# A change to a kernel

A Trainium2 kernel in Tile for eight cores. Each change is traced through the code before it is run; then its result is given, and at the end why.

## The inputs

From the reference program:

~~~python
kernel_name = 'mk_xattn_ffn_d1_seqx_r2_276421'
~~~

The reference program's inputs, by name, type and shape, before any split over the cores:

~~~text
x: bfloat16 [8, 1024, 512]
ctx_1024: bfloat16 [8, 1024, 512]
L0_xattn_Wq: bfloat16 [512, 512]
L0_xattn_bq: bfloat16 [512]
L0_xattn_Wk: bfloat16 [512, 512]
L0_xattn_bk: bfloat16 [512]
L0_xattn_Wv: bfloat16 [512, 512]
L0_xattn_bv: bfloat16 [512]
L0_xattn_Wo: bfloat16 [512, 512]
L0_xattn_bo: bfloat16 [512]
L0_ffn_expert_sel: bfloat16 [16, 512]
L0_ffn_keys: bfloat16 [16, 512, 128]
L0_ffn_values: bfloat16 [16, 128, 512]
L0_ffn_route_scale: bfloat16 [1]
~~~

## The kernel

This version passes the check below.

~~~python
import contextlib
import math
from concourse import bass, mybir
from concourse.libnrt import (PhysicalAddress, get_dma_mask_from_physical, logical_to_physical_core_id)
BF = mybir.dt.bfloat16
F32 = mybir.dt.float32
ALU = mybir.AluOpType
ACTF = mybir.ActivationFunctionType
ENG = mybir.EngineType
def input_shard_spec():
    return {}
def kernel(tc, ins, outs):
    nc = tc.nc
    out = outs[0]
    NB, NH, HD = 8, 16, 32
    SC = 1.0 / math.sqrt(HD)
    xall = ins["x"].rearrange("r (b p) d -> r p b d", p=128)
    call = ins["ctx_1024"].rearrange("r (b p) d -> r p b d", p=128)
    def xv(lo, hi, r):
        return xall[bass.ds(r, 1), :, lo:hi, :].rearrange("r p b d -> p (r b) d")
    def cv(lo, hi, r):
        return call[bass.ds(r, 1), :, lo:hi, :].rearrange("r p b d -> p (r b) d")
    wv = {n: ins["L0_xattn_W" + n].rearrange("(c p) m -> p c m", p=128) for n in "qkvo"}
    keysv = ins["L0_ffn_keys"].rearrange("e (c p) h -> p e c h", p=128)
    valsv = ins["L0_ffn_values"].rearrange("e p d -> p e d")
    pieces = [(b, 0, 512) for b in range(6)] + [(b, u, 256) for b in (6, 7) for u in (0, 256)]
    NP = len(pieces)
    stage = [nc.dram_tensor(f"stage{k}", [7, 128, w], BF) for k, (_, _, w) in enumerate(pieces)]
    stage.append(nc.dram_tensor("stagef", [7, 128, 1], F32))
    FULL = 128.0 * 128.0
    gdr = [nc.dram_tensor(f"gdr{c}", [16, 256], BF) for c in range(4)]
    with contextlib.ExitStack() as es:
        cst = es.enter_context(tc.sbuf_pool(name="cst", bufs=1))
        wk = es.enter_context(tc.sbuf_pool(name="wk", bufs=2))
        ps = es.enter_context(tc.psum_pool(name="ps", bufs=1))
        def k4(shape, name):
            return wk.tile(shape, BF, name=name, tag="k4", bufs=9)
        XT = cst.tile([128, NB, 512], BF, name="XT")
        xt = [XT[:, i, :] for i in range(NB)]
        xb = [cst.tile([128, 512], F32, name=f"xb{i}") for i in range(NB)]
        ctxt = [k4([128, 4, 512], f"ctx{i}") for i in range(2)]
        W = {n: k4([128, 4, 512], f"W{n}") for n in "kqv"}
        W["o"] = cst.tile([128, 4, 512], BF, name="Wo")
        keys = cst.tile([128, 16, 4, 128], BF, name="keys")
        vals = cst.tile([128, 16, 512], BF, name="vals")
        brow = cst.tile([8, 128], BF, name="brow")
        bo_bc = cst.tile([128, 512], BF, name="bo_bc")
        bv_bc = cst.tile([128, 512], BF, name="bv_bc")
        rs_bf = cst.tile([128, 1], BF, name="rs_bf")
        sel = cst.tile([16, 512], BF, name="sel")
        regions = contextlib.ExitStack()
        regions.enter_context(tc.manual_schedule(engines={ENG.PE, ENG.Activation, ENG.DVE, ENG.Pool, ENG.SP}))
        for arm in tc.SwitchCoreId([ENG.SP], n=128):
            r = arm.logical % 8
            nc.sync.dma_start(out=XT[:, 0:2], in_=xall[r, :, 0:2, :])
            nc.sync.dma_start(out=ctxt[0][:, 0:2], in_=call[r, :, 0:2, :])
        nc.scalar.dma_start(out=brow[4:8, :], in_=ins["L0_xattn_bk"].rearrange("(c p) -> c p", p=128))
        nc.scalar.dma_start(out=brow[0:4, :], in_=ins["L0_xattn_bq"].rearrange("(c p) -> c p", p=128))
        nc.sync.dma_start(out=W["k"][:], in_=wv["k"])
        nc.sync.dma_start(out=W["q"][:], in_=wv["q"])
        pid = nc.sync.partition_id()
        ident = cst.tile([128, 128], BF, name="ident")
        nc.gpsimd.memset(ident[:], 1.0)
        nc.gpsimd.affine_select(out=ident[:], in_=ident[:], pattern=[[-1, 128]], compare_op=ALU.is_equal, fill=0.0, base=0, channel_multiplier=1)
        nhalf = cst.tile([128, 1], F32, name="nhalf")
        nc.gpsimd.memset(nhalf[:], -0.5)
        nc.sync.dma_start(out=XT[:, 2:4], in_=xv(2, 4, pid))
        nc.sync.dma_start(out=ctxt[0][:, 2:4], in_=cv(2, 4, pid))
        nc.sync.dma_start(out=W["v"][:], in_=wv["v"])
        nc.sync.dma_start(out=XT[:, 4:8], in_=xv(4, 8, pid))
        nc.gpsimd.dma_start(out=bv_bc[:], in_=ins["L0_xattn_bv"][:].partition_broadcast(128))
        nc.gpsimd.dma_start(out=bo_bc[:], in_=ins["L0_xattn_bo"][:].partition_broadcast(128))
        nc.gpsimd.dma_start(out=sel[:], in_=ins["L0_ffn_expert_sel"][:, :])
        nc.gpsimd.dma_start(out=rs_bf[:], in_=ins["L0_ffn_route_scale"][:].partition_broadcast(128))
        nc.sync.dma_start(out=W["o"][:], in_=wv["o"])
        nc.sync.dma_start(out=ctxt[1][:], in_=cv(4, 8, pid))
        for q in range(2):
            nc.sync.dma_start(out=keys[:, 8 * q:8 * q + 8], in_=keysv[:, 8 * q:8 * q + 8])
        for q in range(2):
            nc.sync.dma_start(out=vals[:, 8 * q:8 * q + 8], in_=valsv[:, 8 * q:8 * q + 8])
        def fp(shape, dt=F32, name="f"):
            return ps.tile(shape, dt, name=name, tag="F", bufs=3)
        ap_ = fp
        Vt = [cst.tile([128, NH, HD + 1], BF, name=f"V{j}") for j in range(NB)]
        for j in range(NB):
            nc.gpsimd.memset(Vt[j][:, :, HD:HD + 1], 1.0)
        QT = [cst.tile([128, 1024], BF, name=f"QT{m}") for m in range(4)]
        KT = [cst.tile([128, 1024], BF, name=f"KT{m}") for m in range(4)]
        slow = []
        clock = [0]
        def chain(*items):
            t = clock[0]
            for d, fn in items:
                t += d
                slow.append((t, fn))
        poolq = []
        def pooled(d, fn):
            poolq.append((clock[0] + d, fn))
        def P(force=False):
            k = 0
            while k < len(poolq):
                if force or poolq[k][0] <= clock[0]:
                    poolq.pop(k)[1]()
                else:
                    k += 1
        def S(n):
            P()
            k = 0
            while n and k < len(slow):
                if slow[k][0] <= clock[0]:
                    slow.pop(k)[1]()
                    n -= 1
                else:
                    k += 1
        def drain(test):
            while not test():
                clock[0] += 1
                S(1)
        xns = {}
        def ln(key, src):
            st = wk.tile([128, 6], F32, name="st", bufs=6)
            mv = wk.tile([128, 2], F32, name="mv", bufs=6)
            rstd = wk.tile([128, 1], F32, name="rstd", bufs=6)
            def apply():
                xn = wk.tile([128, 512], BF, name="xn", bufs=5)
                nc.vector.tensor_scalar(out=xn[:], in0=src, scalar1=mv[:, 0:1], scalar2=rstd[:], op0=ALU.subtract, op1=ALU.mult)
                xns[key] = xn
            def power():
                nc.gpsimd.tensor_tensor(out=rstd[:], in0=rstd[:], in1=nhalf[:], op=ALU.pow)
            def eps():
                nc.vector.tensor_scalar(out=rstd[:], in0=mv[:, 1:2], scalar1=1e-5, scalar2=None, op0=ALU.add)
                power()
            chain((0, lambda: nc.vector.bn_stats(out=st[:], in_=src)),
                  (1, lambda: nc.vector.bn_aggr(out=mv[:], in_=st[:])),
                  (1, eps),
                  (4, apply))
        def ln_pair(i, d=0):
            st = wk.tile([128, 2, 6], F32, name="st2", bufs=3)
            mv = wk.tile([128, 2, 2], F32, name="mv2", bufs=3)
            rstd = wk.tile([128, 2, 1], F32, name="rstd2", bufs=3)
            def stats(u):
                nc.vector.bn_stats(out=st[:, u, :], in_=xt[i + u])
            def aggr(u):
                nc.vector.bn_aggr(out=mv[:, u, :], in_=st[:, u, :])
            def eps():
                nc.vector.tensor_scalar(out=rstd[:], in0=mv[:, :, 1:2], scalar1=1e-5, scalar2=None, op0=ALU.add)
                nc.gpsimd.tensor_tensor(out=rstd[:], in0=rstd[:], in1=nhalf[:].unsqueeze(1).to_broadcast([128, 2, 1]), op=ALU.pow)
            def apply(u):
                xn = wk.tile([128, 512], BF, name="xn", bufs=5)
                nc.vector.tensor_scalar(out=xn[:], in0=xt[i + u], scalar1=mv[:, u, 0:1], scalar2=rstd[:, u, :], op0=ALU.subtract, op1=ALU.mult)
                xns["x", i + u] = xn
            def fin():
                eps()
                for u in range(2):
                    lazy["x", i + u] = lambda u=u: apply(u)
            def early():
                for u in range(2):
                    if ("x", i + u) in lazy:
                        lazy.pop(("x", i + u))()
            ops = [lambda: stats(0), lambda: stats(1), lambda: aggr(0), lambda: aggr(1), fin]
            if d:
                chain(*((d if k == 0 else 0, o) for k, o in enumerate(ops)), (3, early))
            else:
                for o in ops:
                    o()
                chain((1, early))
        lazy = {}
        def xn_get(key):
            if key[0] == "x":
                drain(lambda: key in lazy or key in xns)
            if key in lazy:
                lazy.pop(key)()
            drain(lambda: key in xns)
            return xns.pop(key)
        def transp4(pt, src):
            for c in range(4):
                nc.tensor.transpose(pt[:, c, :], src[:, 128 * c:128 * c + 128], ident[:])
        bT = cst.tile([128, 8], F32, name="bT")
        def unit_tr(dst, src, eng):
            pt = fp([128, 4, 128], BF, "pt")
            transp4(pt, src)
            if eng == "a":
                return lambda: nc.scalar.copy(out=dst, in_=pt[:])
            return lambda: nc.vector.tensor_copy(out=dst, in_=pt[:])
        def unit_kq(T, w, bcol, src, q, m2, eng):
            p = fp([128, 2, 256])
            for u in range(2):
                m = 2 * m2 + u
                for c in range(4):
                    nc.tensor.matmul(p[:, u, :], W[w][:, c, 128 * m:128 * m + 128], src[:, c, :], start=(c == 0), stop=(c == 3))
            def ev():
                for u in range(2):
                    m = 2 * m2 + u
                    dst = T[m][:, 256 * q:256 * q + 256]
                    if eng == "a":
                        nc.scalar.activation(out=dst, in_=p[:, u, :], func=ACTF.Identity, bias=bT[:, bcol + m:bcol + m + 1])
                    else:
                        nc.vector.tensor_scalar(out=dst, in0=p[:, u, :], scalar1=bT[:, bcol + m:bcol + m + 1], scalar2=None, op0=ALU.add)
            return ev
        def unit_v(j):
            cT, b = cTq[j // 2], j % 2
            p = fp([128, 512])
            for c in range(4):
                nc.tensor.matmul(p[:], cT[:, c, 128 * b:128 * b + 128], W["v"][:, c, :], start=(c == 0), stop=(c == 3))
            return lambda: nc.vector.tensor_tensor(out=Vt[j][:, :, 0:HD], in0=p[:].rearrange("p (h d) -> p h d", d=HD), in1=bv_bc[:].rearrange("p (h d) -> p h d", d=HD), op=ALU.add)
        queue = []
        pend = []
        later = []
        def flush():
            while pend:
                pend.pop(0)()
        def F(n=1):
            for _ in range(n):
                clock[0] += 1
                if queue:
                    fn, dl = queue.pop(0)
                    if dl < 99:
                        flush()
                    ev = fn()
                    ls = list(later)
                    later.clear()
                    flush()
                    for f in ls:
                        f()
                    if ev is not None:
                        pend.append(ev)
                else:
                    flush()
                S(2)
        cTq = {}
        xTq = {}
        def tr_c(i, eng):
            if i % 2 == 0:
                cTq[i // 2] = wk.tile([128, 4, 256], BF, name="cT", bufs=3)
            return unit_tr(cTq[i // 2][:, :, 128 * (i % 2):128 * (i % 2) + 128], ctxt[i // 4][:, i % 4, :], eng)
        def tr_x(i, eng):
            if i % 2 == 0:
                xTq[i // 2] = wk.tile([128, 4, 256], BF, name="xT", bufs=2)
            return unit_tr(xTq[i // 2][:, :, 128 * (i % 2):128 * (i % 2) + 128], xn_get(("x", i)), eng)
        def put(fn, dl=99):
            queue.append((fn, dl))
        zero = cst.tile([128, 512], BF, name="zero")
        nc.vector.memset(zero[:], 0.0)
        dps = ps.tile([128, 8, HD + 1], F32, name="dps", tag="O", bufs=1)
        def warm(n):
            for _ in range(n):
                nc.tensor.matmul(dps[:].rearrange("p a b -> p (a b)"), zero[:, 0:128], zero[:, 0:264], start=True, stop=True)
        warm(16)
        ln_pair(0)
        for i in range(2):
            put(lambda i=i: tr_c(i, "a"))
        F(2)
        warm(9)
        pb = ap_([128, 8], BF, "pb")
        nc.tensor.transpose(pb[:], brow[:], ident[0:8, 0:8])
        flush()
        put(lambda: unit_kq(KT, "k", 4, cTq[0], 0, 0, "a"))
        put(lambda: tr_x(0, "v"))
        put(lambda: unit_kq(KT, "k", 4, cTq[0], 0, 1, "a"))
        put(lambda: (warm(4), tr_x(1, "v"), ln_pair(2))[1])
        nc.scalar.copy(out=bT[:], in_=pb[:])
        F(4)
        flush()
        warm(4)
        put(lambda: unit_kq(QT, "q", 0, xTq[0], 0, 0, "a"))
        F(1)
        flush()
        drain(lambda: not slow)
        selT = cst.tile([128, 4, 16], BF, name="selT")
        rs = cst.tile([128, 1], F32, name="rs")
        def unit_sel():
            psel = fp([128, 4, 16], BF, "psel")
            for c in range(4):
                nc.tensor.transpose(psel[:, c, :], sel[:, 128 * c:128 * c + 128], ident[0:16, 0:16])
            def ev():
                nc.vector.tensor_copy(out=selT[:], in_=psel[:])
                nc.vector.tensor_copy(out=rs[:], in_=rs_bf[:])
            return ev
        def add_xb(i):
            nc.gpsimd.tensor_tensor(out=xb[i][:], in0=xt[i], in1=bo_bc[:], op=ALU.add)
        def TX(i, e="v"):
            put(lambda: tr_x(i, e), 0)
        def TC(i, e="v"):
            put(lambda: tr_c(i, e), 0)
        def Q(q, m):
            put(lambda: unit_kq(QT, "q", 0, xTq[q], q, m, "v"), 0)
        def K(q, m):
            put(lambda: unit_kq(KT, "k", 4, cTq[q], q, m, "a"), 0)
        def V(j):
            put(lambda: unit_v(j), 0)
        put(lambda: unit_kq(QT, "q", 0, xTq[0], 0, 1, "a"), 0)
        TX(2, "a"), TX(3, "a"), V(0), Q(1, 0), V(1), Q(1, 1)
        TC(2), TC(3), K(1, 0), K(1, 1), V(2), TX(4)
        TX(5), Q(2, 0), Q(2, 1), TC(4), TC(5), put(unit_sel, 0), V(3)
        K(2, 0), K(2, 1), TX(6), TX(7), V(4)
        Q(3, 0), Q(3, 1), TC(6), TC(7), V(5)
        K(3, 0), K(3, 1), V(6), V(7)
        PT = {}
        def scores(j, g):
            if not 0 <= j < NB:
                return
            lo = 128 if j == 0 else 0
            hi = 256 if j == NB - 1 else 384
            q0 = 128 * (j - 1)
            s = ps.tile([128, 4, 512], F32, name="s", tag="S", bufs=1)
            for i in range(4):
                nc.tensor.matmul(s[:, i, lo:hi], KT[g][32 * i:32 * i + 32, 128 * j:128 * j + 128],
                                 QT[g][32 * i:32 * i + 32, q0 + lo:q0 + hi], start=True, stop=True,
                                 tile_position=(32 * i, 0))
            pt = wk.tile([128, 4, 384], BF, name="PT", bufs=15)
            nc.scalar.activation(out=pt[:, :, lo:hi], in_=s[:, :, lo:hi], func=ACTF.Exp, scale=SC)
            def masks():
                if j > 0:
                    nc.gpsimd.affine_select(out=pt[:, :, 0:128], in_=pt[:, :, 0:128], pattern=[[0, 4], [1, 128]], compare_op=ALU.is_ge, fill=0.0, base=0, channel_multiplier=-1)
                if j < NB - 1:
                    nc.gpsimd.affine_select(out=pt[:, :, 256:384], in_=pt[:, :, 256:384], pattern=[[0, 4], [-1, 128]], compare_op=ALU.is_ge, fill=0.0, base=0, channel_multiplier=1)
            pooled(2, masks)
            PT[j, g] = pt
        st = {}
        rcall = cst.tile([128, NB, NH], F32, name="rcall")
        def ok(b):
            return 0 <= b < NB
        def pv(b, h2):
            js = [j for j in (b - 1, b, b + 1) if ok(j)]
            o = ps.tile([128, 8, HD + 1], F32, name="o", tag="O", bufs=1)
            for k in range(8):
                h = 8 * h2 + k
                for j in js:
                    sl = 128 * (b - j + 1)
                    nc.tensor.matmul(o[:, k, :], PT[j, h // 4][:, h % 4, sl:sl + 128], Vt[j][:, h, :], start=(j == js[0]), stop=(j == js[-1]))
            st["o"] = o
        def norm(b, h2):
            o = st["o"]
            if h2 == 0:
                st["ao"] = wk.tile([128, 512], BF, name="ao", bufs=2)
            rc = rcall[:, b, 8 * h2:8 * h2 + 8].unsqueeze(2)
            nc.vector.reciprocal(out=rc, in_=o[:, :, HD:HD + 1])
            nc.vector.tensor_tensor(out=st["ao"][:, 256 * h2:256 * h2 + 256].rearrange("p (h d) -> p h d", d=HD), in0=o[:, :, 0:HD], in1=rc.to_broadcast([128, 8, HD]), op=ALU.mult)
        x2T = {}
        gT = {}
        gbc = {}
        lsd = {}
        def router(a, lg):
            c, u = divmod(a, 2)
            if u == 0:
                lsd[c] = wk.tile([128, 2, 16], F32, name="ls", bufs=2)
            ls = lsd[c]
            nc.vector.tensor_copy(out=ls[:, u, :], in_=lg[:])
            if u == 0:
                return
            ex = wk.tile([128, 2, 16], F32, name="ex", bufs=2)
            m8 = wk.tile([128, 2, 8], F32, name="m8", bufs=2)
            sg = wk.tile([128, 2, 16], F32, name="sg", bufs=2)
            gs = wk.tile([128, 2, 16], F32, name="gs", bufs=2)
            sm = wk.tile([128, 2, 1], F32, name="sm", bufs=2)
            gb = wk.tile([128, 2, 16], BF, name="gb", bufs=2)
            hold = {}
            def vmax(v):
                nc.vector.max(out=m8[:, v, :], in_=ls[:, v, :])
            def pick(v):
                nc.vector.scalar_tensor_tensor(out=gs[:, v, :], in0=ls[:, v, :], scalar=m8[:, v, 3:4], in1=sg[:, v, :], op0=ALU.is_ge, op1=ALU.mult, accum_out=sm[:, v, :])
            def gate(v):
                nc.vector.tensor_scalar(out=gb[:, v, :], in0=gs[:, v, :], scalar1=sm[:, v, :], scalar2=rs[:], op0=ALU.mult, op1=ALU.mult)
            def tr():
                pg = hold["pg"] = ap_([16, 2, 128], BF, "pg")
                for v in range(2):
                    nc.tensor.transpose(pg[:, v, :], gb[:, v, :], ident[:])
            def fin():
                nc.vector.tensor_copy(out=gT[c][:], in_=hold["pg"][:].rearrange("p a b -> p (a b)"))
                nc.sync.dma_start(out=gdr[c][:], in_=gT[c][:])
                gbc[c] = []
                for q in range(2):
                    t = k4([128, 8, 256], "gbc")
                    nc.sync.dma_start(out=t[:], in_=gdr[c][8 * q:8 * q + 8, :].partition_broadcast(128))
                    gbc[c].append(t)
                queue_ffn(c)
            nc.scalar.activation(out=ex[:], in_=ls[:], func=ACTF.Exp, scale=-1.0)
            chain((0, lambda: vmax(0)), (0, lambda: vmax(1)),
                  (0, lambda: nc.vector.tensor_scalar(out=ex[:], in0=ex[:], scalar1=1.0, scalar2=None, op0=ALU.add)),
                  (1, lambda: nc.vector.reciprocal(out=sg[:], in_=ex[:])),
                  (0, lambda: pick(0)), (0, lambda: pick(1)),
                  (1, lambda: nc.vector.tensor_scalar(out=sm[:], in0=sm[:], scalar1=1e-9, scalar2=None, op0=ALU.max)),
                  (0, lambda: nc.vector.reciprocal(out=sm[:], in_=sm[:])),
                  (0, lambda: gate(0)), (0, lambda: gate(1)),
                  (1, tr), (1, fin))
        cc = regions.enter_context(tc.collective(replica_groups=[list(range(8))], shared_outs=[s[:] for s in stage], sems=NP + 1))
        XL = cst.tile([128, 4, 256], BF, name="XL")
        flag = cst.tile([128, 1], F32, name="flag")
        frow = cst.tile([1, 8], F32, name="frow")
        nc.vector.memset(frow[:], FULL)
        ones = cst.tile([128, 128], BF, name="ones")
        nc.vector.memset(ones[:], 1.0)
        def src(c):
            return flag[:] if c == NP else xt[c] if c < 6 else XL[:, c - 6, :]
        def unit_flag():
            lo = wk.tile([128, NB, NH], F32, name="lo", bufs=1)
            cnt = wk.tile([128, 1], F32, name="cnt", bufs=1)
            cb = wk.tile([128, 1], BF, name="cb", bufs=1)
            nc.vector.tensor_scalar(out=lo[:], in0=rcall[:], scalar1=1e-30, scalar2=None, op0=ALU.is_ge)
            nc.vector.scalar_tensor_tensor(out=lo[:], in0=rcall[:], scalar=1e30, in1=lo[:], op0=ALU.is_le, op1=ALU.mult, accum_out=cnt[:])
            nc.vector.tensor_copy(out=cb[:], in_=cnt[:])
            def tr():
                pf = fp([128, 1], F32, "pf")
                nc.tensor.matmul(pf[:], ones[:], cb[:], start=True, stop=True)
                def ev():
                    nc.vector.tensor_copy(out=flag[:], in_=pf[:])
                    later.append(lambda: send(NP))
                    stores.append(NP)
                return ev
            queue.insert(min(3, len(queue)), (tr, 99))
        def send(c):
            for arm in tc.SwitchCoreId([ENG.Pool], n=128):
                lg = arm.logical
                r = lg % 8
                dst = logical_to_physical_core_id(lg - r, arm.node_id_4, trn_type="TRN2")
                me = arm.pa.phys
                if r != 0:
                    mask = get_dma_mask_from_physical(me, dst)
                    pa = PhysicalAddress.from_phys(dst)
                    cc.remote_dma(stage[c][r - 1], src(c), remote_sem=cc.sems[c], pid=pa.pnc, routing_id=pa.rid, dma_engine_mask=mask)
                else:
                    cc.wait_entry_barrier(synchronizes=[stage[c][:]])
                    n = sum(bin(get_dma_mask_from_physical(logical_to_physical_core_id(lg + q, arm.node_id_4, trn_type="TRN2"), me)).count("1") for q in range(1, 8))
                    cc.wait_inc(cc.sems[c], n, acquire=[stage[c][:]])
        def store(cs):
            with tc.If(pid == 0):
                for c in cs:
                    if c == NP:
                        nc.sync.dma_start(out=frow[0:1, 0:1], in_=flag[0:1, :])
                        nc.sync.dma_start(out=frow[0:1, 1:8], in_=stage[NP][:, 0:1, :].rearrange("q o z -> (o z) q"), allow_slow_non_contiguous=True)
                        continue
                    i, c0, w = pieces[c]
                    nc.sync.dma_start(out=out[0, 128 * i:128 * i + 128, c0:c0 + w], in_=src(c))
                    nc.sync.dma_start(out=out[1:8, 128 * i:128 * i + 128, c0:c0 + w], in_=stage[c][:])
        stores = []
        sent = {}
        def flush_stores(s):
            ready = [c for c in stores if sent.setdefault(c, s) < s]
            if ready:
                store(ready)
                for c in ready:
                    stores.remove(c)
        def queue_ffn(c):
            hT = [None, None]
            def f1(k):
                if k % 4 == 0:
                    hT[k // 4] = k4([128, 8, 256], "hT")
                p = fp([128, 2, 256])
                for u in range(2):
                    for cc_ in range(4):
                        nc.tensor.matmul(p[:, u, :], keys[:, 2 * k + u, cc_, :], x2T[c][:, cc_, :], start=(cc_ == 0), stop=(cc_ == 3))
                kk = 2 * (k % 4)
                h = hT[k // 4]
                g = gbc[c][k // 4]
                return lambda: nc.vector.scalar_tensor_tensor(out=h[:, kk:kk + 2, :], in0=p[:], scalar=0.0, in1=g[:, kk:kk + 2, :], op0=ALU.max, op1=ALU.mult)
            hold = {}
            def f2(b, k):
                i = 2 * c + b
                if k == 0:
                    hold[b] = fp([128, 512])
                p = hold[b]
                for e in range(4 * k, 4 * k + 4):
                    nc.tensor.matmul(p[:], hT[e // 8][:, e % 8, 128 * b:128 * b + 128], vals[:, e, :], start=(e == 0), stop=(e == 15))
                if k < 3:
                    return None
                def ev():
                    nc.vector.tensor_tensor(out=xt[i], in0=p[:], in1=xb[i][:], op=ALU.add)
                    later.append(lambda: send(i))
                    stores.append(i)
                return ev
            def f2h(b, u, k):
                cs = slice(256 * u, 256 * u + 256)
                n = 6 + 2 * b + u
                if k == 0:
                    hold["h", b, u] = fp([128, 256])
                p = hold["h", b, u]
                for e in range(8 * k, 8 * k + 8):
                    nc.tensor.matmul(p[:], hT[e // 8][:, e % 8, 128 * b:128 * b + 128], vals[:, e, cs], start=(e == 0), stop=(e == 15))
                if k < 1:
                    return None
                def ev():
                    nc.vector.tensor_tensor(out=XL[:, n - 6, :], in0=p[:], in1=xb[6 + b][:, cs], op=ALU.add)
                    later.append(lambda: send(n))
                    stores.append(n)
                return ev
            for k in range(8):
                put(lambda k=k: f1(k))
            for b in range(2):
                if c == 3:
                    for u in range(2):
                        for k in range(2):
                            put(lambda b=b, u=u, k=k: f2h(b, u, k))
                    continue
                for k in range(4):
                    put(lambda b=b, k=k: f2(b, k))
        def slot(s, T):
            b = s - 2
            a = s - 3
            flush()
            P(True)
            done = [0]
            def FF():
                n = T[done[0]]
                done[0] += 1
                if n:
                    F(n)
                elif s < 2:
                    clock[0] += 1
                    flush()
                    S(2)
                    d = fp([128, 512], F32, "d")
                    for _ in range(2):
                        nc.tensor.matmul(d[:], zero[:, 0:128], zero[:], start=True, stop=True)
                else:
                    clock[0] += 1
                    flush()
                    S(2)
            scores(s, 0)
            if ok(b):
                pv(b, 0)
            FF()
            if ok(b):
                norm(b, 0)
            if s < 1:
                ln_pair(4, 2)
                ln_pair(6, 18)
            scores(s, 1)
            if ok(b):
                pv(b, 1)
            FF()
            if ok(b):
                norm(b, 1)
            if ok(a):
                c = a // 2
                if a % 2 == 0:
                    x2T[c] = wk.tile([128, 4, 256], BF, name="x2T", bufs=2)
                    gT[c] = wk.tile([16, 256], BF, name="gT", bufs=2)
            scores(s, 2)
            FF()
            if ok(b):
                pt = ap_([128, 4, 128], BF, "pt")
                transp4(pt, st["ao"])
            FF()
            if ok(b):
                aoT = wk.tile([128, 4, 128], BF, name="aoT", bufs=2)
                nc.vector.tensor_copy(out=aoT[:], in_=pt[:])
            FF()
            if ok(b):
                p = ap_([128, 512])
                for cc_ in range(4):
                    nc.tensor.matmul(p[:], aoT[:, cc_, :], W["o"][:, cc_, :], start=(cc_ == 0), stop=(cc_ == 3))
            FF()
            scores(s, 3)
            if ok(b):
                nc.vector.tensor_tensor(out=xb[b][:], in0=p[:], in1=xb[b][:], op=ALU.add)
                ln(("y", b), xb[b][:])
            if ok(a):
                xn = xn_get(("y", a))
                pt = ap_([128, 4, 128], BF, "pt")
                transp4(pt, xn)
            FF()
            if ok(a):
                nc.vector.tensor_copy(out=x2T[c][:, :, 128 * (a % 2):128 * (a % 2) + 128], in_=pt[:])
                lg = ap_([128, 16], F32, "lg")
                for cc_ in range(4):
                    nc.tensor.matmul(lg[:], x2T[c][:, cc_, 128 * (a % 2):128 * (a % 2) + 128], selT[:, cc_, :], start=(cc_ == 0), stop=(cc_ == 3))
            FF()
            if ok(a):
                router(a, lg)
        pooled(9, lambda: add_xb(0))
        E = (1, 1, 0, 1, 1, 0, 1, 0)
        G = (2, 1, 1, 0, 1, 1, 1, 1)
        for s, T in enumerate([(2, 2, 2, 0, 0, 0, 1, 0), (2, 1, 1, 0, 0, 0, 1, 1), (2, 1, 0, 1, 1, 1, 1, 0), E, E,
                               (1, 1, 0, 0, 1, 0, 0, 0), (1, 1, 1, 0, 1, 1, 1, 1), (1, 1, 1, 0, 1, 1, 1, 1), G, G, G]):
            slot(s, T)
            if s == 9:
                unit_flag()
            if s == 10:
                for _ in range(3):
                    F(1)
            if s < 7:
                pooled(4, lambda s=s: add_xb(s + 1))
            flush_stores(s)
        drain(lambda: not slow)
        P(True)
        k = 0
        while queue:
            F(1)
            k += 1
            flush_stores(100 + k // 2)
        flush()
        for f in later:
            f()
        for c in list(stores):
            store([c])
        def tr_to(dst, src):
            pt = fp([128, 4, 128], BF, "pt")
            transp4(pt, src)
            nc.vector.tensor_copy(out=dst, in_=pt[:])
        def norm_rows(src):
            s6 = wk.tile([128, 6], F32, name="st", bufs=6)
            mv = wk.tile([128, 2], F32, name="mv", bufs=6)
            rstd = wk.tile([128, 1], F32, name="rstd", bufs=6)
            xn = wk.tile([128, 512], BF, name="xn", bufs=5)
            nc.vector.bn_stats(out=s6[:], in_=src)
            nc.vector.bn_aggr(out=mv[:], in_=s6[:])
            nc.vector.tensor_scalar(out=rstd[:], in0=mv[:, 1:2], scalar1=1e-5, scalar2=None, op0=ALU.add)
            nc.gpsimd.tensor_tensor(out=rstd[:], in0=rstd[:], in1=nhalf[:], op=ALU.pow)
            nc.vector.tensor_scalar(out=xn[:], in0=src, scalar1=mv[:, 0:1], scalar2=rstd[:], op0=ALU.subtract, op1=ALU.mult)
            return xn
        def exact_batch(r):
            nc.sync.dma_start(out=XT[:], in_=xv(0, NB, r))
            ct = [k4([128, 4, 512], "ct") for _ in range(2)]
            for u in range(2):
                nc.sync.dma_start(out=ct[u][:], in_=cv(4 * u, 4 * u + 4, r))
            for i in range(NB):
                blk = slice(128 * i, 128 * i + 128)
                for kind in range(2):
                    T = wk.tile([128, 4, 128], BF, name="aoT", bufs=2)
                    tr_to(T[:], norm_rows(xt[i]) if kind else ct[i // 4][:, i % 4, :])
                    p = fp([128, 4, 128])
                    for m in range(4):
                        for c in range(4):
                            nc.tensor.matmul(p[:, m, :], W["q" if kind else "k"][:, c, 128 * m:128 * m + 128], T[:, c, :], start=(c == 0), stop=(c == 3))
                    for m in range(4):
                        bc = m + (0 if kind else 4)
                        nc.vector.tensor_scalar(out=(QT if kind else KT)[m][:, blk], in0=p[:, m, :], scalar1=bT[:, bc:bc + 1], scalar2=None, op0=ALU.add)
                    if not kind:
                        p = fp([128, 512])
                        for c in range(4):
                            nc.tensor.matmul(p[:], T[:, c, :], W["v"][:, c, :], start=(c == 0), stop=(c == 3))
                        nc.vector.tensor_tensor(out=Vt[i][:, :, 0:HD], in0=p[:].rearrange("p (h d) -> p h d", d=HD), in1=bv_bc[:].rearrange("p (h d) -> p h d", d=HD), op=ALU.add)
                add_xb(i)
            for i in range(NB):
                exact_block(r, i)
        def exact_block(r, i):
            js = [j for j in (i - 1, i, i + 1) if ok(j)]
            nk = 128 * len(js)
            k0 = 128 * js[0]
            ao = wk.tile([128, 512], BF, name="ao", bufs=2)
            for h in range(NH):
                g, u = divmod(h, 4)
                rows = slice(32 * u, 32 * u + 32)
                p = fp([128, 384])
                nc.tensor.matmul(p[:, 0:nk], QT[g][rows, 128 * i:128 * i + 128], KT[g][rows, k0:k0 + nk], start=True, stop=True, tile_position=(32 * u, 0))
                sc = wk.tile([128, 384], F32, name="sc", tag="k4", bufs=9)
                nc.vector.tensor_scalar(out=sc[:, 0:nk], in0=p[:, 0:nk], scalar1=SC, scalar2=None, op0=ALU.mult)
                if i > 0:
                    nc.gpsimd.affine_select(out=sc[:, 0:128], in_=sc[:, 0:128], pattern=[[1, 128]], compare_op=ALU.is_ge, fill=-1e9, base=0, channel_multiplier=-1)
                if i < NB - 1:
                    nc.gpsimd.affine_select(out=sc[:, nk - 128:nk], in_=sc[:, nk - 128:nk], pattern=[[-1, 128]], compare_op=ALU.is_ge, fill=-1e9, base=0, channel_multiplier=1)
                mx = wk.tile([128, 1], F32, name="mx", bufs=2)
                nc.vector.tensor_reduce(out=mx[:], in_=sc[:, 0:nk], axis=mybir.AxisListType.X, op=ALU.max)
                nc.vector.tensor_scalar(out=mx[:], in0=mx[:], scalar1=-1.0, scalar2=None, op0=ALU.mult)
                pb_ = wk.tile([128, 4, 128], BF, name="eP", tag="k4", bufs=9)
                sm_ = wk.tile([128, 1], F32, name="es", bufs=2)
                nc.scalar.activation(out=pb_[:].rearrange("p a b -> p (a b)")[:, 0:nk], in_=sc[:, 0:nk], func=ACTF.Exp, bias=mx[:], accum_out=sm_[:])
                pt = fp([128, 4, 128], BF, "pt")
                for k in range(len(js)):
                    nc.tensor.transpose(pt[:, k, :], pb_[:, k, :], ident[:])
                pT = wk.tile([128, 4, 128], BF, name="ePT", tag="k4", bufs=9)
                nc.vector.tensor_copy(out=pT[:, 0:len(js), :], in_=pt[:, 0:len(js), :])
                o = fp([128, HD])
                for k, j in enumerate(js):
                    nc.tensor.matmul(o[:], pT[:, k, :], Vt[j][:, h, 0:HD], start=(k == 0), stop=(k == len(js) - 1))
                rc = wk.tile([128, 1], F32, name="er", bufs=2)
                nc.vector.reciprocal(out=rc[:], in_=sm_[:])
                nc.vector.tensor_scalar(out=ao[:, 32 * h:32 * h + 32], in0=o[:], scalar1=rc[:], scalar2=None, op0=ALU.mult)
            aoT = wk.tile([128, 4, 128], BF, name="aoT", bufs=2)
            tr_to(aoT[:], ao)
            p = fp([128, 512])
            for c in range(4):
                nc.tensor.matmul(p[:], aoT[:, c, :], W["o"][:, c, :], start=(c == 0), stop=(c == 3))
            nc.vector.tensor_tensor(out=xb[i][:], in0=p[:], in1=xb[i][:], op=ALU.add)
            yT = wk.tile([128, 4, 128], BF, name="aoT", bufs=2)
            tr_to(yT[:], norm_rows(xb[i][:]))
            lg = fp([128, 16], F32, "lg")
            for c in range(4):
                nc.tensor.matmul(lg[:], yT[:, c, :], selT[:, c, :], start=(c == 0), stop=(c == 3))
            ls = wk.tile([128, 16], F32, name="els", bufs=1)
            ex = wk.tile([128, 16], F32, name="eex", bufs=1)
            m8 = wk.tile([128, 8], F32, name="em8", bufs=1)
            gs = wk.tile([128, 16], F32, name="egs", bufs=1)
            sm = wk.tile([128, 1], F32, name="esm", bufs=1)
            nc.vector.tensor_copy(out=ls[:], in_=lg[:])
            nc.vector.max(out=m8[:], in_=ls[:])
            nc.scalar.activation(out=ex[:], in_=ls[:], func=ACTF.Exp, scale=-1.0)
            nc.vector.tensor_scalar(out=ex[:], in0=ex[:], scalar1=1.0, scalar2=None, op0=ALU.add)
            nc.vector.reciprocal(out=ex[:], in_=ex[:])
            nc.vector.scalar_tensor_tensor(out=gs[:], in0=ls[:], scalar=m8[:, 3:4], in1=ex[:], op0=ALU.is_ge, op1=ALU.mult, accum_out=sm[:])
            nc.vector.tensor_scalar(out=sm[:], in0=sm[:], scalar1=1e-9, scalar2=None, op0=ALU.max)
            nc.vector.reciprocal(out=sm[:], in_=sm[:])
            nc.vector.tensor_scalar(out=gs[:], in0=gs[:], scalar1=sm[:], scalar2=rs[:], op0=ALU.mult, op1=ALU.mult)
            acc = ps.tile([128, 4, 512], F32, name="acc", tag="S", bufs=1)
            for g in range(4):
                p = fp([128, 4, 128])
                for u in range(4):
                    for c in range(4):
                        nc.tensor.matmul(p[:, u, :], yT[:, c, :], keys[:, 4 * g + u, c, :], start=(c == 0), stop=(c == 3))
                hg = wk.tile([128, 4, 128], BF, name="hg", tag="k4", bufs=9)
                for u in range(4):
                    nc.vector.tensor_scalar(out=hg[:, u, :], in0=p[:, u, :], scalar1=0.0, scalar2=gs[:, 4 * g + u:4 * g + u + 1], op0=ALU.max, op1=ALU.mult)
                hT = wk.tile([128, 4, 128], BF, name="hTe", tag="k4", bufs=9)
                tr_to(hT[:], hg[:].rearrange("p a b -> p (a b)"))
                for u in range(4):
                    e = 4 * g + u
                    nc.tensor.matmul(acc[:, 0, :], hT[:, u, :], vals[:, e, :], start=(e == 0), stop=(e == 15))
            oe = wk.tile([128, 512], BF, name="ao", bufs=2)
            nc.vector.tensor_tensor(out=oe[:], in0=acc[:, 0, :], in1=xb[i][:], op=ALU.add)
            nc.sync.dma_start(out=out[bass.ds(r, 1), 128 * i:128 * i + 128, :].rearrange("r p d -> p (r d)"), in_=oe[:])
        low = cst.tile([1, 1], F32, name="low")
        badi = cst.tile([1, 1], mybir.dt.int32, name="badi")
        nc.vector.tensor_reduce(out=low[:], in_=frow[:], axis=mybir.AxisListType.X, op=ALU.min)
        nc.vector.tensor_scalar(out=badi[:], in0=low[:], scalar1=FULL - 0.5, scalar2=None, op0=ALU.is_lt)
        regions.close()
        bad = nc.values_load(badi[0:1, 0:1], min_val=0, max_val=1)
        with tc.If(bad > 0):
            for n in "kqv":
                W[n] = k4([128, 4, 512], "W" + n)
                nc.sync.dma_start(out=W[n][:], in_=wv[n])
            with tc.For_i(0, NB) as r:
                exact_batch(r)
~~~

## The check

Each version is built for the chip and then run in the instruction-level simulator with its race detector on. The run must end, and the outputs must be finite and agree with the reference within bounds. A version can fail by a data race, a semaphore race, a deadlock, NaN or inf, wrong values, a read of memory that it has not written, or a refusal by the build. The simulator fills memory that was never written with NaN and refuses most reads of bytes that still belong to an earlier tile. Tile gives a tile its slot at its first write; tiles of one tag take their slots in the order in which the code first writes them, while other ready work may be reordered; a deadlock over slots is found when the kernel is built.

## Change 1, to the kernel above

~~~diff
--- before.py
+++ after.py
@@ -23,7 +23,7 @@
     wv = {n: ins["L0_xattn_W" + n].rearrange("(c p) m -> p c m", p=128) for n in "qkvo"}
     keysv = ins["L0_ffn_keys"].rearrange("e (c p) h -> p e c h", p=128)
     valsv = ins["L0_ffn_values"].rearrange("e p d -> p e d")
-    pieces = [(b, 0, 512) for b in range(6)] + [(b, u, 256) for b in (6, 7) for u in (0, 256)]
+    pieces = [(b, 0, 512) for b in range(6)] + [(6, 0, 256), (6, 256, 256), (7, 0, 256), (7, 256, 128), (7, 384, 128)]
     NP = len(pieces)
     stage = [nc.dram_tensor(f"stage{k}", [7, 128, w], BF) for k, (_, _, w) in enumerate(pieces)]
     stage.append(nc.dram_tensor("stagef", [7, 128, 1], F32))
@@ -56,8 +56,9 @@
             nc.sync.dma_start(out=ctxt[0][:, 0:2], in_=call[r, :, 0:2, :])
         nc.scalar.dma_start(out=brow[4:8, :], in_=ins["L0_xattn_bk"].rearrange("(c p) -> c p", p=128))
         nc.scalar.dma_start(out=brow[0:4, :], in_=ins["L0_xattn_bq"].rearrange("(c p) -> c p", p=128))
-        nc.sync.dma_start(out=W["k"][:], in_=wv["k"])
-        nc.sync.dma_start(out=W["q"][:], in_=wv["q"])
+        for u in range(2):
+            for n in "kq":
+                nc.sync.dma_start(out=W[n][:, :, 256 * u:256 * u + 256], in_=wv[n][:, :, 256 * u:256 * u + 256])
         pid = nc.sync.partition_id()
         ident = cst.tile([128, 128], BF, name="ident")
         nc.gpsimd.memset(ident[:], 1.0)
@@ -67,11 +68,11 @@
         nc.sync.dma_start(out=XT[:, 2:4], in_=xv(2, 4, pid))
         nc.sync.dma_start(out=ctxt[0][:, 2:4], in_=cv(2, 4, pid))
         nc.sync.dma_start(out=W["v"][:], in_=wv["v"])
+        nc.sync.dma_start(out=bv_bc[:], in_=ins["L0_xattn_bv"][:].partition_broadcast(128))
         nc.sync.dma_start(out=XT[:, 4:8], in_=xv(4, 8, pid))
-        nc.gpsimd.dma_start(out=bv_bc[:], in_=ins["L0_xattn_bv"][:].partition_broadcast(128))
-        nc.gpsimd.dma_start(out=bo_bc[:], in_=ins["L0_xattn_bo"][:].partition_broadcast(128))
-        nc.gpsimd.dma_start(out=sel[:], in_=ins["L0_ffn_expert_sel"][:, :])
-        nc.gpsimd.dma_start(out=rs_bf[:], in_=ins["L0_ffn_route_scale"][:].partition_broadcast(128))
+        nc.sync.dma_start(out=bo_bc[:], in_=ins["L0_xattn_bo"][:].partition_broadcast(128))
+        nc.sync.dma_start(out=sel[:], in_=ins["L0_ffn_expert_sel"][:, :])
+        nc.sync.dma_start(out=rs_bf[:], in_=ins["L0_ffn_route_scale"][:].partition_broadcast(128))
         nc.sync.dma_start(out=W["o"][:], in_=wv["o"])
         nc.sync.dma_start(out=ctxt[1][:], in_=cv(4, 8, pid))
         for q in range(2):
@@ -87,6 +88,8 @@
         QT = [cst.tile([128, 1024], BF, name=f"QT{m}") for m in range(4)]
         KT = [cst.tile([128, 1024], BF, name=f"KT{m}") for m in range(4)]
         slow = []
+        banked = set()
+        tight = [False]
         clock = [0]
         def chain(*items):
             t = clock[0]
@@ -107,7 +110,7 @@
             P()
             k = 0
             while n and k < len(slow):
-                if slow[k][0] <= clock[0]:
+                if slow[k][0] <= clock[0] and not (tight[0] and slow[k][1] in banked):
                     slow.pop(k)[1]()
                     n -= 1
                 else:
@@ -132,8 +135,8 @@
                 power()
             chain((0, lambda: nc.vector.bn_stats(out=st[:], in_=src)),
                   (1, lambda: nc.vector.bn_aggr(out=mv[:], in_=st[:])),
-                  (1, eps),
-                  (4, apply))
+                  (0, eps),
+                  (2, apply))
         def ln_pair(i, d=0):
             st = wk.tile([128, 2, 6], F32, name="st2", bufs=3)
             mv = wk.tile([128, 2, 2], F32, name="mv2", bufs=3)
@@ -226,7 +229,7 @@
                         pend.append(ev)
                 else:
                     flush()
-                S(2)
+                S(3)
         cTq = {}
         xTq = {}
         def tr_c(i, eng):
@@ -245,27 +248,41 @@
         def warm(n):
             for _ in range(n):
                 nc.tensor.matmul(dps[:].rearrange("p a b -> p (a b)"), zero[:, 0:128], zero[:, 0:264], start=True, stop=True)
-        warm(16)
-        ln_pair(0)
+        warm(14)
+        lnf = []
+        for i in range(2):
+            st0 = wk.tile([128, 6], F32, name="st", bufs=6)
+            mv0 = wk.tile([128, 2], F32, name="mv", bufs=6)
+            rstd0 = wk.tile([128, 1], F32, name="rstd", bufs=6)
+            nc.vector.bn_stats(out=st0[:], in_=xt[i])
+            nc.vector.bn_aggr(out=mv0[:], in_=st0[:])
+            nc.vector.tensor_scalar(out=rstd0[:], in0=mv0[:, 1:2], scalar1=1e-5, scalar2=None, op0=ALU.add)
+            nc.gpsimd.tensor_tensor(out=rstd0[:], in0=rstd0[:], in1=nhalf[:], op=ALU.pow)
+            lnf.append((mv0, rstd0))
         for i in range(2):
             put(lambda i=i: tr_c(i, "a"))
         F(2)
-        warm(9)
+        for i in range(2):
+            xn = wk.tile([128, 512], BF, name="xn", bufs=5)
+            nc.vector.tensor_scalar(out=xn[:], in0=xt[i], scalar1=lnf[i][0][:, 0:1], scalar2=lnf[i][1][:], op0=ALU.subtract, op1=ALU.mult)
+            xns["x", i] = xn
+            if i == 0:
+                e0 = tr_x(0, "v")
+                e0()
         pb = ap_([128, 8], BF, "pb")
         nc.tensor.transpose(pb[:], brow[:], ident[0:8, 0:8])
         flush()
+        nc.scalar.copy(out=bT[:], in_=pb[:])
         put(lambda: unit_kq(KT, "k", 4, cTq[0], 0, 0, "a"))
-        put(lambda: tr_x(0, "v"))
-        put(lambda: unit_kq(KT, "k", 4, cTq[0], 0, 1, "a"))
-        put(lambda: (warm(4), tr_x(1, "v"), ln_pair(2))[1])
-        nc.scalar.copy(out=bT[:], in_=pb[:])
-        F(4)
+        F(1)
+        put(lambda: tr_x(1, "v"))
+        F(1)
         flush()
-        warm(4)
+        warm(3)
         put(lambda: unit_kq(QT, "q", 0, xTq[0], 0, 0, "a"))
         F(1)
         flush()
-        drain(lambda: not slow)
+        ln_pair(2)
         selT = cst.tile([128, 4, 16], BF, name="selT")
         rs = cst.tile([128, 1], F32, name="rs")
         def unit_sel():
@@ -288,13 +305,12 @@
             put(lambda: unit_kq(KT, "k", 4, cTq[q], q, m, "a"), 0)
         def V(j):
             put(lambda: unit_v(j), 0)
-        put(lambda: unit_kq(QT, "q", 0, xTq[0], 0, 1, "a"), 0)
-        TX(2, "a"), TX(3, "a"), V(0), Q(1, 0), V(1), Q(1, 1)
-        TC(2), TC(3), K(1, 0), K(1, 1), V(2), TX(4)
-        TX(5), Q(2, 0), Q(2, 1), TC(4), TC(5), put(unit_sel, 0), V(3)
-        K(2, 0), K(2, 1), TX(6), TX(7), V(4)
-        Q(3, 0), Q(3, 1), TC(6), TC(7), V(5)
-        K(3, 0), K(3, 1), V(6), V(7)
+        K(0, 1), put(lambda: unit_kq(QT, "q", 0, xTq[0], 0, 1, "v"), 0), TC(2), TC(3)
+        TX(2), TX(3), Q(1, 0), Q(1, 1), V(0), K(1, 0), V(1), K(1, 1)
+        TX(4), TX(5), V(2), Q(2, 0), Q(2, 1), TC(4)
+        TC(5), V(3), K(2, 0), K(2, 1), put(unit_sel, 0)
+        TX(6), TX(7), V(4), Q(3, 0), Q(3, 1)
+        TC(6), TC(7), V(5), K(3, 0), K(3, 1), V(6), V(7)
         PT = {}
         def scores(j, g):
             if not 0 <= j < NB:
@@ -341,6 +357,7 @@
         gbc = {}
         lsd = {}
         def router(a, lg):
+            print('SLOT router',a,clock[0],[t for t,_ in slow])
             c, u = divmod(a, 2)
             if u == 0:
                 lsd[c] = wk.tile([128, 2, 16], F32, name="ls", bufs=2)
@@ -373,6 +390,7 @@
                     t = k4([128, 8, 256], "gbc")
                     nc.sync.dma_start(out=t[:], in_=gdr[c][8 * q:8 * q + 8, :].partition_broadcast(128))
                     gbc[c].append(t)
+                print('PUSH',c,len(queue))
                 queue_ffn(c)
             nc.scalar.activation(out=ex[:], in_=ls[:], func=ACTF.Exp, scale=-1.0)
             chain((0, lambda: vmax(0)), (0, lambda: vmax(1)),
@@ -383,15 +401,19 @@
                   (0, lambda: nc.vector.reciprocal(out=sm[:], in_=sm[:])),
                   (0, lambda: gate(0)), (0, lambda: gate(1)),
                   (1, tr), (1, fin))
+            banked.update((tr, fin))
         cc = regions.enter_context(tc.collective(replica_groups=[list(range(8))], shared_outs=[s[:] for s in stage], sems=NP + 1))
-        XL = cst.tile([128, 4, 256], BF, name="XL")
+        XL = cst.tile([128, 2, 512], BF, name="XL")
         flag = cst.tile([128, 1], F32, name="flag")
         frow = cst.tile([1, 8], F32, name="frow")
         nc.vector.memset(frow[:], FULL)
         ones = cst.tile([128, 128], BF, name="ones")
         nc.vector.memset(ones[:], 1.0)
         def src(c):
-            return flag[:] if c == NP else xt[c] if c < 6 else XL[:, c - 6, :]
+            if c == NP:
+                return flag[:]
+            i, c0, w = pieces[c]
+            return xt[c] if c < 6 else XL[:, i - 6, c0:c0 + w]
         def unit_flag():
             lo = wk.tile([128, NB, NH], F32, name="lo", bufs=1)
             cnt = wk.tile([128, 1], F32, name="cnt", bufs=1)
@@ -468,18 +490,18 @@
                     later.append(lambda: send(i))
                     stores.append(i)
                 return ev
-            def f2h(b, u, k):
-                cs = slice(256 * u, 256 * u + 256)
-                n = 6 + 2 * b + u
+            def f2h(n, k, nk):
+                i, c0, w = pieces[n]
+                b = i - 6
                 if k == 0:
-                    hold["h", b, u] = fp([128, 256])
-                p = hold["h", b, u]
-                for e in range(8 * k, 8 * k + 8):
-                    nc.tensor.matmul(p[:], hT[e // 8][:, e % 8, 128 * b:128 * b + 128], vals[:, e, cs], start=(e == 0), stop=(e == 15))
-                if k < 1:
+                    hold["h", n] = fp([128, 256])
+                p = hold["h", n]
+                for e in range(16 // nk * k, 16 // nk * (k + 1)):
+                    nc.tensor.matmul(p[:, 0:w], hT[e // 8][:, e % 8, 128 * b:128 * b + 128], vals[:, e, c0:c0 + w], start=(e == 0), stop=(e == 15))
+                if k < nk - 1:
                     return None
                 def ev():
-                    nc.vector.tensor_tensor(out=XL[:, n - 6, :], in0=p[:], in1=xb[6 + b][:, cs], op=ALU.add)
+                    nc.vector.tensor_tensor(out=XL[:, b, c0:c0 + w], in0=p[:, 0:w], in1=xb[i][:, c0:c0 + w], op=ALU.add)
                     later.append(lambda: send(n))
                     stores.append(n)
                 return ev
@@ -487,9 +509,11 @@
                 put(lambda k=k: f1(k))
             for b in range(2):
                 if c == 3:
-                    for u in range(2):
-                        for k in range(2):
-                            put(lambda b=b, u=u, k=k: f2h(b, u, k))
+                    for n in range(6, NP):
+                        nk = pieces[n][2] // 128
+                        if pieces[n][0] == 6 + b:
+                            for k in range(nk):
+                                put(lambda n=n, k=k, nk=nk: f2h(n, k, nk))
                     continue
                 for k in range(4):
                     put(lambda b=b, k=k: f2(b, k))
@@ -507,14 +531,14 @@
                 elif s < 2:
                     clock[0] += 1
                     flush()
-                    S(2)
+                    S(3)
                     d = fp([128, 512], F32, "d")
                     for _ in range(2):
                         nc.tensor.matmul(d[:], zero[:, 0:128], zero[:], start=True, stop=True)
                 else:
                     clock[0] += 1
                     flush()
-                    S(2)
+                    S(3)
             scores(s, 0)
             if ok(b):
                 pv(b, 0)
@@ -530,54 +554,54 @@
             FF()
             if ok(b):
                 norm(b, 1)
+            scores(s, 2)
             if ok(a):
                 c = a // 2
                 if a % 2 == 0:
-                    x2T[c] = wk.tile([128, 4, 256], BF, name="x2T", bufs=2)
+                    x2T[c] = wk.tile([128, 4, 256], BF, name="x2T", bufs=3)
                     gT[c] = wk.tile([16, 256], BF, name="gT", bufs=2)
-            scores(s, 2)
-            FF()
+                xn = xn_get(("y", a))
+                py = ap_([128, 4, 128], BF, "pt")
+                transp4(py, xn)
             if ok(b):
                 pt = ap_([128, 4, 128], BF, "pt")
                 transp4(pt, st["ao"])
+            if ok(a):
+                nc.vector.tensor_copy(out=x2T[c][:, :, 128 * (a % 2):128 * (a % 2) + 128], in_=py[:])
+            tight[0] = ok(b)
             FF()
+            tight[0] = False
             if ok(b):
                 aoT = wk.tile([128, 4, 128], BF, name="aoT", bufs=2)
                 nc.vector.tensor_copy(out=aoT[:], in_=pt[:])
             FF()
+            scores(s, 3)
             if ok(b):
                 p = ap_([128, 512])
                 for cc_ in range(4):
                     nc.tensor.matmul(p[:], aoT[:, cc_, :], W["o"][:, cc_, :], start=(cc_ == 0), stop=(cc_ == 3))
+            if ok(a):
+                lg = ps.tile([128, 16], F32, name="lg", tag="O", bufs=1)
+                for cc_ in range(4):
+                    nc.tensor.matmul(lg[:], x2T[c][:, cc_, 128 * (a % 2):128 * (a % 2) + 128], selT[:, cc_, :], start=(cc_ == 0), stop=(cc_ == 3))
+            tight[0] = ok(b)
             FF()
-            scores(s, 3)
+            tight[0] = False
             if ok(b):
                 nc.vector.tensor_tensor(out=xb[b][:], in0=p[:], in1=xb[b][:], op=ALU.add)
                 ln(("y", b), xb[b][:])
             if ok(a):
-                xn = xn_get(("y", a))
-                pt = ap_([128, 4, 128], BF, "pt")
-                transp4(pt, xn)
+                router(a, lg)
             FF()
-            if ok(a):
-                nc.vector.tensor_copy(out=x2T[c][:, :, 128 * (a % 2):128 * (a % 2) + 128], in_=pt[:])
-                lg = ap_([128, 16], F32, "lg")
-                for cc_ in range(4):
-                    nc.tensor.matmul(lg[:], x2T[c][:, cc_, 128 * (a % 2):128 * (a % 2) + 128], selT[:, cc_, :], start=(cc_ == 0), stop=(cc_ == 3))
-            FF()
-            if ok(a):
-                router(a, lg)
         pooled(9, lambda: add_xb(0))
-        E = (1, 1, 0, 1, 1, 0, 1, 0)
-        G = (2, 1, 1, 0, 1, 1, 1, 1)
-        for s, T in enumerate([(2, 2, 2, 0, 0, 0, 1, 0), (2, 1, 1, 0, 0, 0, 1, 1), (2, 1, 0, 1, 1, 1, 1, 0), E, E,
-                               (1, 1, 0, 0, 1, 0, 0, 0), (1, 1, 1, 0, 1, 1, 1, 1), (1, 1, 1, 0, 1, 1, 1, 1), G, G, G]):
+        G = (2, 1, 1, 1, 2, 1)
+        A = (1, 1, 1, 1, 1, 1)
+        E = (1, 1, 1, 0, 1, 1)
+        for s, T in enumerate([A, A, A, E, E, E, A, G, G, G, G, G]):
+            print('SLOT',s,len(queue),clock[0],len(slow))
             slot(s, T)
             if s == 9:
                 unit_flag()
-            if s == 10:
-                for _ in range(3):
-                    F(1)
             if s < 7:
                 pooled(4, lambda s=s: add_xb(s + 1))
             flush_stores(s)
~~~

### Trace

1. Hunks in order.
 - `pieces`: batch 7's second half becomes two 128-wide pieces, so NP goes from 10 to 11. `stage` and `sems=NP + 1` follow.
 - Wk and Wq arrive as four column halves on SP. The bias, `sel` and `rs_bf` loads move from Pool to SP.
 - `banked`/`tight` hold back router items `tr` and `fin`. The `ln` chain is shortened, and `S(2)` becomes `S(3)`.
 - The prologue normalises x blocks 0 and 1 directly. The `warm` counts drop, K(0,1) moves into the queue, and `ln_pair(2)` comes last.
 - The queue list is reordered.
 - `print` lines are added. `XL` becomes [128, 2, 512], and `src` and `f2h` index by piece.
 - `slot` has six `FF()` calls instead of eight. `scores(s, 2)` follows `norm(b, 1)`, `py` joins tag F, `lg` moves to tag O, and x2T gets 3 buffers.
 - The schedule becomes A, A, A, E, E, E, A, G×5.

2. Piece sizes. Do `XL`, `stage` and `out` agree? For n=9, pieces gives (7, 256, 128). `src(9)` is `XL[:, 1, 256:384]`, width 128, and stage 9 is [7, 128, 128]. For n=10, the source is `XL[:, 1, 384:512]`. `nk = pieces[n][2] // 128` is 2 or 1. With nk=1, `range(16 // nk * k, ...)` is 0 to 15 in one unit, with start at e=0 and stop at e=15. For nk=2 it is 0..7 then 8..15. The flag uses index NP=11 in `stage`, `cc.sems` and `src`. This closes.

3. Weight halves. For u=0 the columns 0:256 of k and q arrive, then 256:512. `unit_kq` with m2=0 reads columns 0:256 and m2=1 reads 256:512, so the two passes of the loop write everything. `bv_bc`, `bo_bc`, `sel` and `rs_bf` keep their writers under the same names, only on another queue, and no cast is involved: all four tiles are BF beside the kernel's other weight loads, which SP already carries.

4. Prologue. `xns["x", 0]` is set before `tr_x(0, "v")`, so `xn_get` finds it at once. Its first `drain` test is `key in lazy or key in xns`, already true. `e0()` fills half of `xTq[0]`. The later `F(1)` for `tr_x(1)` plus `flush()` fills the rest, before `unit_kq(QT, ..., 0, 0, "a")`. `bT` is copied from `pb` before the first K evacuation. After the last `F(1); flush()`, KT[0], KT[1], QT[0] and QT[1] hold columns 0:256. KT[2], KT[3], QT[2] and QT[3] hold nothing: both K(0,1) and Q(0,1) are now queue entries.

5. Do the queued units finish before `scores` reads their results? The queue starts: 0 K(0,1), 1 Q(0,1), 2 TC2, 3 TC3, 4 TX2, 5 TX3, 6 Q(1,0), 7 Q(1,1), 8 V0. All have dl=0. In `F`, such a unit runs `flush()` first (the previous unit's evacuation), then `fn()`, then `pend.append(ev)`. A unit's write into QT or KT is therefore emitted only at the next `F` or `flush`.

6. Slot 0 by hand, with A = (1, 1, 1, 1, 1, 1).
 - `flush()` finds `pend` empty. `scores(0, 0)` reads KT[0] and QT[0], which are written.
 - FF 0 pops K(0,1): matmuls emitted, its evacuation pending.
 - `ln_pair(4, 2)` and `ln_pair(6, 18)` only call `chain`. `scores(0, 1)` reads KT[1] and QT[1], which are written.
 - FF 1 pops Q(0,1): `flush()` emits K(0,1)'s evacuation, so KT[2] and KT[3] columns 0:256 are written. Q(0,1)'s evacuation enters `pend`.
 - `norm` is skipped, as b=-2.
 - `scores(0, 2)` now runs. With j=0, lo=128, hi=384 and q0=-128, it reads `QT[g][32 * i:32 * i + 32, q0 + lo:q0 + hi]`, that is QT[2][:, 0:256].

7. Does anything emit Q(0,1)'s evacuation between FF 1 and that read? `S` and `P` run only `slow` and `poolq`; `pend` is emptied only by `flush`. The only calls there are the closing `S(3)` of `F` and the `ok(b)` guard. `scores` contains no flush. The writer `dst = T[m][:, 256 * q:256 * q + 256]` for m=2 is emitted in FF 2, after the read. Code order gives the matmul no earlier write to depend on, so it reads QT[2] bytes that nothing has written. In the earlier schedule slot 0 ran two units per early FF, with Q(0,1) first in the queue, so the write came earlier.

8. Is this an isolated slip? Slot 0 runs exactly six units, entries 0 to 5. Slot 1 opens with `flush()`, then `scores(1, 0)` with q0=0, lo=0, hi=384, reading QT[0][:, 0:384]. Columns 256:384 come from Q(1,0), entry 6, which is popped only in FF 0 of slot 1, after the read. The same shortage returns at `scores(1, 1)`: QT[1][:, 256:384] has Q(1,0) popped in FF 0, but its evacuation waits until FF 1. Two more reads of unwritten columns follow the first.

9. Slots of tag F (3 banks). At a slot boundary at most one tile is held, by `pend` or by an unfinished `f2`. `py` and `pt` make three. `py` is released by its copy before FF 2, leaving room for the new unit. Router times relative to its call are 0,0,0,1,1,1,2,2,2,2,3,4. In G slots FF 2 is T0+5, where `tight` skips `tr`; FF 3 emits `tr` and `fin` in the same `S(3)`. In slot 5 (E), FF 3 may emit `tr` alone, with `fin` held through FF 4, but the queue still holds dl=0 projection units that flush before allocating, so the count stays at 3. No cycle shows.

10. `lg` in tag O: its first write follows `norm(b, 1)`, the last reader of `o`, and `router` copies it before the next slot's `pv`. This closes with `nc.vector.tensor_copy(out=ls[:, u, :], in_=lg[:])`. `x2T` with three buffers is ample for pairs of slots.

11. Weighing. The prints, piece split and PSUM moves are sound on the printed lines. The certain fault on every schedule is the read of QT[2][:, 0:256] in slot 0, followed by QT[0][:, 256:384] in slot 1. Simulated memory there starts as NaN, which would spread through Exp, but the unwritten read comes before any such spread. The builder might instead object to a tile read before its first write; the printed lines show no such rule. The forecast is a failure by reading memory that was never written.

Verdict before the run: it reads memory that it has not written, or goes out of bounds (chance of passing: 4 in 100).

### Result

The version read memory that it had not written, or went out of bounds.

~~~text
concourse.bass_interp.WorkerFailure: Worker process crashed during simulation: 1 (exit code 1), 2 (exit code 1), 3 (exit code 1), 4 (exit code 1), 5 (exit code 1), 6 (exit code 1), 7 (exit code 1), 8 (exit code 1)
Worker 1 raised RuntimeError: Attempt to read data for sbuf tensor QT2_429 (id: 40) accessed memory that's uninitialized
(The other workers' errors are in this exception's `raised`, and on stderr.)
~~~

## Trying a fix

Steps 6 and 7 found it: worker 1's uninitialised QT2_429 is QT[2][:, 0:256]. With this queue order, three pops before `scores(0, 2)` and seven before slot 1 are enough. The same shortage leaves selT unwritten at slot 3's `lg`, so unit_sel moves ahead of K(2, 0).

~~~diff
--- before.py
+++ after.py
@@ -309,5 +309,5 @@
         TX(2), TX(3), Q(1, 0), Q(1, 1), V(0), K(1, 0), V(1), K(1, 1)
         TX(4), TX(5), V(2), Q(2, 0), Q(2, 1), TC(4)
-        TC(5), V(3), K(2, 0), K(2, 1), put(unit_sel, 0)
+        TC(5), V(3), put(unit_sel, 0), K(2, 0), K(2, 1)
         TX(6), TX(7), V(4), Q(3, 0), Q(3, 1)
         TC(6), TC(7), V(5), K(3, 0), K(3, 1), V(6), V(7)
@@ -598,5 +598,5 @@
         A = (1, 1, 1, 1, 1, 1)
         E = (1, 1, 1, 0, 1, 1)
-        for s, T in enumerate([A, A, A, E, E, E, A, G, G, G, G, G]):
+        for s, T in enumerate([(2, 1, 1, 1, 1, 1), A, A, E, E, E, A, G, G, G, G, G]):
             print('SLOT',s,len(queue),clock[0],len(slow))
             slot(s, T)
~~~

TC2 now flushes Q(0,1) before `scores(0, 2)`, and Q(1,0) is flushed at slot 1. Counts of 7, 13, 19, 24, 29 and 34 units before slots 1 to 6 cover every Q, K and V read; selT is written by slot 3's third FF. Tag F stays within three tiles. A hidden slot deadlock or a race in the reshuffled tail remains possible, but the recount found neither. Chance of passing: 85 in 100.

The patched version passed the check.

The pass shows that the patched version builds and that the checked reads on the paths this run executed find written bytes; it was not run on a chip. The patch cures the fault and gives up nothing of the change. No run tested the `unit_sel` move alone, but with only the new tuple that unit would be taken in FF 4 of slot 3, too late. "cover every Q, K and V read" is false: Q(1,1), the eighth unit, and V(7), the 35th, come in slots 1 and 6, still early enough.

## Why change 1 failed

Tile draws a dependency only on accesses that the code has already made, so a parked evacuation protects no read placed ahead of its `flush()`. The old kernel had Q(0,1) at the queue's head and `(2, 2, 2, ...)`, so FF 0 emitted its evacuation. The same rule covers `lg`: its operand must be written earlier in the code. A chip would be harmed (not run): the scores of head groups 0, 1 and 2 would use stale bytes, as the code's order shows.

The trace in hindsight. Steps 5 to 7 decided it.
Step 8 is false in "Two more reads of unwritten columns follow the first": slot 1 has three. FF 1 pops Q(1,1) and parks its write, so `scores(1, 2)` reads `QT[2]` columns 256:384 unwritten, besides `scores(1, 0)` and `scores(1, 1)`.
The trace also missed `selT`: `unit_sel` is entry 22, taken in FF 5 of slot 3, while that slot's `lg` matmuls read `selT` before FF 4.
The patched version has none of these: Q(1,0) is taken in FF 5 of slot 0, Q(1,1) in FF 0 of slot 1 and evacuated in FF 1, and `unit_sel` in FF 1 of slot 3 and evacuated in FF 2.
Step 1's "batch 7" is the row block 7 of each core's output.
Step 9 is too wide in "In G slots FF 2 is T0+5, where `tight` skips `tr`": in slot 11 `b` is 9, so `tight` is never set and `tr` need not wait for FF 3; no `py` or `pt` is taken in that slot.
Its "No cycle shows" stands: a deadlock over slots is found when the kernel is built, and both versions got past the build.

To carry over. When a hand-made schedule is reordered, walk each slot with the queue and note when each deferred evacuation is emitted, then compare that with every read placed between the filler steps, including small operands such as `selT`.
